# A change to a kernel

A Trainium2 kernel in raw Bass. Each change is traced through the code before it is run; then its result is given, and at the end why.

## The inputs

From the reference program:

~~~python
kernel_name = 'mk_recurrent_d1_jaxref_r8_c5c083'
~~~

The reference program's inputs, by name, type and shape:

~~~text
L0_attn_query: float32 [16, 256, 128]
L0_attn_W_qkv: float32 [384, 128]
L0_attn_b_qkv: float32 [384]
L0_attn_W_out: float32 [128, 128]
L0_attn_b_out: float32 [128]
L0_attn_weight_q: float32 [16, 3, 8]
L0_attn_weight_v: float32 [16, 3, 8]
L0_ffn_gate_W: float32 [128, 8]
L0_ffn_gate_b: float32 [8]
L0_ffn_W1: float32 [8, 128, 256]
L0_ffn_b1: float32 [8, 256]
L0_ffn_W2: float32 [8, 256, 128]
L0_ffn_b2: float32 [8, 128]
L0_ffn_ln_gamma: float32 [128]
L0_ffn_ln_beta: float32 [128]
~~~

## The kernel

This version passes the check below. Parts that the changes do not touch are left out, as marked.

~~~python
from contextlib import ExitStack
import numpy as np
import concourse.bass as bass
from concourse import mybir
F32 = mybir.dt.float32
BF16 = mybir.dt.bfloat16
I32 = mybir.dt.int32
U32 = mybir.dt.uint32
ALU = mybir.AluOpType
ACT = mybir.ActivationFunctionType
AX_X = mybir.AxisListType.X
P = 128
E = 8
H = 256
TOKENS = 16 * 256
TILES = TOKENS // P
GT = 8
GROUPS = TILES // GT
ST = 4
STEPS = TILES // ST
K = 2
REG = TOKENS + P
ROWS = (E + 1) * REG
EXPERT_TILES = TILES - 1 + E
RING = 8
NORM_V = (5, 2, 2, 2)
BEFORE = 4
BETWEEN = 5
LN_GROUPS = ((0, 1), (1, GROUPS))
PAIR = 2
TABLE = 48
PADS = 12
W1_COLS = H + 2
ROW1 = P + 4
ROW2 = 2 * P + 2
NOWHERE = 1.0e6
EPS = 1e-5
C1 = 0.7071067811865476
# ... lines 39 to 52 left out
LEVELS = ((0, 16), (16, 32), (32, 64), (64, 128))
def consts():
    pad1 = np.zeros((P, ROW1), np.float32)
    pad1[:, P] = pad1[:, P + 3] = NOWHERE
    pad2 = np.zeros((P, ROW2), np.float32)
    pad2[:, 2 * P + 1] = NOWHERE
    p, t = np.arange(P), np.arange(TILES)
    line = np.concatenate([np.arange(E), np.tile(np.arange(E) * REG, K),
                           np.tril(np.ones((E, E))).ravel(), np.arange(EXPERT_TILES)]).astype(np.float32)
    square = {"identity": np.eye(P), "haar": haar_matrix(), "before": np.triu(np.ones((P, P)), 1),
              "tok": t[None, :] * P + p[:, None], "lines": np.tile(line, (P, 1))}
    return {"consts": np.concatenate([np.asarray(v, np.float32) for v in square.values()], axis=1),
            "haar_t": np.ascontiguousarray(haar_matrix().T), "pad1": pad1, "pad2": pad2}
def build(nc, io, out):
    ctx = ExitStack()
    with ctx:
        def sb(name, shape, dt=F32):
            return ctx.enter_context(nc.sbuf_tensor(name, shape, dt))
        def sem(name):
            return ctx.enter_context(nc.semaphore(name))
        rows1_dram = nc.dram_tensor("rows1", [ROWS, ROW1], F32).ap()
        rows2_dram = nc.dram_tensor("rows2", [ROWS, ROW2], F32).ap()
        z_dram = nc.dram_tensor("z_by_token", [TOKENS, P], F32).ap()
        b2_dram = nc.dram_tensor("b2_parts", [3, E, P], BF16).ap()
# ... lines 77 to 84 left out
        before = sb("before_sb", [P, P], BF16)
        ones = sb("ones", [P, P], BF16)
        LINE = E + K * E + E * E + EXPERT_TILES
# ... lines 88 to 95 left out
        pad1, pad2 = sb("pad1_sb", [P, ROW1]), sb("pad2_sb", [P, ROW2])
        eps_col = sb("eps_col", [P, 1])
        warm = sb("warm", [P, 1])
# ... lines 99 to 126 left out
        carry = sb("carry", [P, K * E])
# ... lines 128 to 136 left out
        past_n = sb("past_n", [1, K, EXPERT_TILES, E])
        t_expert = sb("t_expert", [1, K, EXPERT_TILES])
        t_start = sb("t_start", [1, K, EXPERT_TILES])
        t_row = sb("t_row", [1, K, EXPERT_TILES])
        table_row = sb("table_row", [1, K * TABLE], I32)
        table_expert = sb("table_expert", [1, K * TABLE], I32)
        pad_at = sb("pad_at", [1, K * PADS], I32)
        row_in = [sb(f"row_in_{j}", [P, ROW2]) for j in range(RING)]
        row_out = [sb(f"row_out_{j}", [P, ROW2]) for j in range(RING)]
        place = [sb(f"place_{j}", [P, 1], I32) for j in range(RING)]
        et = [sb(f"et_{b}", [P, P]) for b in range(2)]
        hid = [sb(f"hid_{b}", [P, 2 * P]) for b in range(2)]
        res = [sb(f"res_{b}", [P, P]) for b in range(2)]
# ... lines 150 to 155 left out
        bank = [ctx.enter_context(nc.psum_tensor(f"bank{i}", [P, 512], F32)) for i in range(8)]
        ps_x, ps_lg, ps_rk, ps_q, ps_v, ps_y, ps_s = bank[0:2], bank[2], bank[3], bank[4], bank[5], bank[6], bank[7]
# ... lines 158 to 161 left out
        late_in = sem("late_in")
        b_in = sem("b_in")
        zeroed = sem("zeroed")
# ... lines 165 to 188 left out
        rank_psum = sem("rank_psum")
        places_done = sem("places_done")
        carry_done = sem("carry_done")
        chosen_done = sem("chosen_done")
        slots_done = sem("slots_done")
        meta_done = sem("meta_done")
        sent = [[sem(f"sent_{b}_{t}") for t in range(GT)] for b in range(GROUPS)]
        hx_psum = sem("hx_psum")
        hx_sbuf = sem("hx_sbuf")
        q_psum = sem("q_psum")
        v_psum = sem("v_psum")
        qw_done = sem("qw_done")
        prod_done = sem("prod_done")
# ... lines 202 to 204 left out
        s_sbuf = sem("s_sbuf")
        table_step = sem("table_step")
        table_done = sem("table_done")
        pads_known = sem("pads_known")
        pads1 = sem("pads1")
        pads2 = sem("pads2")
# ... lines 211 to 225 left out
                    self.stats = sem(f"p{k}_stats")
                    self.moments = sem(f"p{k}_moments")
                    self.std = sem(f"p{k}_std")
                    self.rstd = sem(f"p{k}_rstd")
                    self.cent = sem(f"p{k}_cent")
        passes = [Pass(0), Pass(1)]
        z_in = [sem(f"z_in_{n}") for n in range(STEPS)]
        silu_done = sem("silu_done")
        gated = sem("gated")
        out_done = sem("out_done")
        out_stored = sem("out_stored")
        query_v = io["query"].rearrange("b l d -> (b l) d").rearrange("(t p) d -> p t d", p=P)
        out_v = out.rearrange("b l d -> (b l) d").rearrange("(t p) d -> p t d", p=P)
        z_v = z_dram.rearrange("(t p) d -> p t d", p=P)
        def cols(ap, t, n=1):
            return ap[:, t * P:(t + n) * P]
        def by_tile(ap, n):
            return ap.rearrange("p (t c) -> p t c", t=n)
        def entries(eng, table, k, first, n):
            top = (E - 1) if table is table_expert else E * REG
            width = PADS if table is pad_at else TABLE
            _, values = nc.values_load_multi_w_load_instructions(
                table[0:1, bass.ds(first + k * width, n)], engines=[eng.engine], min_val=0, max_val=top,
                skip_runtime_bounds_check_because="VectorE clamps every entry to this range")
            return values
        def fill(eng, k, dst, pad, done):
            for at in entries(eng, pad_at, k, 0, E + 1):
                eng.dma_start(dst[bass.ds(at, P), :], pad[:, :]).then_inc(done, 16)
        def tiles(eng, first, end, step, table=None, k=0, ahead=0):
            def turn(t0, i, n):
                loaded = []
                def entry(j):
                    if not loaded:
                        loaded.extend(entries(eng, table, k, t0 + ahead, n))
                    return loaded[j]
                for j in range(n):
                    step(t0 + j, i + (first + j) // RING, (first + j) % RING, lambda j=j: entry(j))
            loops = (end - first) // RING
            with eng.Fori(0, loops) as i:
                turn(i * RING + first, i, RING)
            rest = first + loops * RING
            if rest < end:
                turn(rest, loops, end - rest)
        block = ctx.enter_context(nc.Block())
        @block.sync
        def _(sp):
            for u in range(2):
                sp.dma_start(by_tile(cols(x, u * ST, ST), ST), query_v[:, u * ST:(u + 1) * ST, :]).then_inc(x_in[u], 16)
            for g in range(1, GROUPS):
                sp.dma_start(by_tile(cols(x, g * GT, GT), GT), query_v[:, g * GT:(g + 1) * GT, :])\
                    .then_inc(x_in[g + 1], 16)
            loads = [(wq[:, :], io["wq_t"]), (wv[:, :], io["wv_t"]), (wo[:, :], io["wo_t"]),
                     (haar_t[:, :], io["haar_t"]), (att_cols[:, :], io["att_cols"]),
                     (vectors_bc[:, :], io["vectors"].rearrange("(a n) -> a n", a=1).to_broadcast([P, 3 * P]))]
            for dst, src in loads:
                sp.dma_start(dst, src).then_inc(att_in, 16)
            sp.dma_start(b2_row[:, :], io["b2"]).then_inc(b_in, 16)
            late = [(w2[:, :].rearrange("p (e c d) -> p e c d", e=E, c=2),
                     io["w2"].rearrange("e (c p) d -> p e c d", p=P)),
                    (w1_all[:, :].rearrange("p (e h) -> p e h", e=E)[:, :, 0:H], io["w1"].rearrange("e p h -> p e h")),
                    (w1_all[:, :].rearrange("p (e h) -> p e h", e=E)[:, :, H:W1_COLS], io["b1"]),
                    (pad1[:, :], io["pad1"]), (pad2[:, :], io["pad2"])]
            for dst, src in late:
                sp.dma_start(dst, src).then_inc(late_in, 16)
            sp.wait_ge(b_parts, 5)
            for k in range(3):
                sp.dma_start(b2_dram[k], b2_part[:, k, :]).then_inc(b_stored, 16)
            sp.wait_ge(b_stored, 48)
            sp.wait_ge(zeroed, 1)
            sp.dma_start(b2[0:3, :], b2_dram.rearrange("k e n -> k (e n)")).then_inc(b_loaded, 16)
            sp.wait_ge(pads_known, 2)
            sp.wait_ge(late_in, 16 * 5)
            fill(sp, 0, rows1_dram, pad1, pads1)
            fill(sp, 1, rows2_dram, pad2, pads2)
            for ps in passes:
                src, width = (rows1_dram, ROW1) if ps.k == 0 else (rows2_dram, ROW2)
                def load_rows(t, turn, j, row):
                    sp.dma_start(row_in[j][:, 0:width], src[bass.ds(row, P), :]).then_inc(ps.rows_in[j], 16)
                sp.wait_ge(table_done, ps.k + 1)
                first = entries(sp, table_row, ps.k, 0, RING)
                if ps.k == 0:
                    for g in range(GROUPS):
                        for t in range(GT):
                            sp.wait_ge(sent[g][t], 16)
                    sp.wait_ge(pads1, 16 * (E + 1))
                else:
                    for j in range(RING):
                        sp.wait_ge(passes[0].sent[j], 16 * len(range(j, EXPERT_TILES, RING)))
                    sp.wait_ge(pads2, 16 * (E + 1))
                    sp.wait_ge(passes[0].row_read, EXPERT_TILES)
                for t, row in enumerate(first):
                    load_rows(t, 0, t, row)
                def step(t, turn, j, row):
                    row = row()
                    sp.wait_ge(ps.row_read, t - RING + 1)
                    load_rows(t, turn, j, row)
                tiles(sp, RING, EXPERT_TILES, step, table_row, ps.k)
            for j in range(RING):
                sp.wait_ge(passes[1].sent[j], 16 * len(range(j, EXPERT_TILES, RING)))
            for n in range(STEPS):
                sp.dma_start(by_tile(cols(z, n * ST, ST), ST), z_v[:, n * ST:(n + 1) * ST, :]).then_inc(z_in[n], 16)
            for n in range(STEPS):
                sp.wait_ge(out_done, n + 1)
                sp.dma_start(out_v[:, n * ST:(n + 1) * ST, :], by_tile(cols(z, n * ST, ST), ST))\
                    .then_inc(out_stored, 16)
            sp.wait_ge(out_stored, 16 * STEPS)
        @block.gpsimd
        def _(pool):
            pool.memset(b2[:, :].bitcast(I32), 0).then_inc(zeroed, 1)
            pool.memset(ones[:, :], 1.0).then_inc(zeroed, 1)
            pool.memset(eps_col[:, :], EPS).then_inc(zeroed, 1)
            for g in range(GROUPS):
                pool.wait_ge(meta_done, g + 1)
                for t in range(GT):
                    pool.indirect_dma_start(
                        out=rows1_dram[:, :], out_offset=bass.IndirectOffsetOnAxis(ap=slot1[g][:, t:t + 1], axis=0),
                        in_=rows[g][:, t, :], in_offset=None,
                        bounds_check=ROWS - 1, oob_is_err=False).then_inc(sent[g][t], 16)
            for ps in passes:
                dst, width, last = (rows2_dram, ROW2, ROWS - 1) if ps.k == 0 else (z_dram, P, TOKENS - 1)
                def step(t, turn, j, _):
                    pool.wait_ge(ps.row_done, t + 1)
                    pool.sem_inc(ps.scattering, 1)
                    pool.indirect_dma_start(
                        out=dst[:, :], out_offset=bass.IndirectOffsetOnAxis(ap=place[j][:, 0:1], axis=0),
                        in_=row_out[j][:, 0:width], in_offset=None,
                        bounds_check=last, oob_is_err=False).then_inc(ps.sent[j], 16)
                tiles(pool, 0, EXPERT_TILES, step)
        @block.tensor
        def _(pe):
            def transposes(g):
                for u in range(2):
                    if g > u:
                        pe.wait_ge(hx_sbuf, g - (g - 1 - u) % 2)
                    for t in range(ST):
                        at = ST * u + t
                        if at < NORM_V[g]:
                            pe.wait_ge(xn_done, sum(NORM_V[:g]) + at + 1)
                        else:
                            pe.wait_ge(xn_act, GT * g + at + 1 - sum(NORM_V[:g + 1]))
                        mm = pe.transpose(cols(ps_x[u], t), rows[g][:, ST * u + t, 0:P], ident[:, :])
                    mm.then_inc(xt_psum, 1)
            def gate(g):
                if g:
                    pe.wait_ge(logits_sbuf, g)
                for u in range(2):
                    pe.wait_ge(xt_sbuf, 2 * g + u + 1)
                    for t in range(ST):
                        at = (ST * u + t) * E
                        mm = pe.matmul(ps_lg[:, at:at + E], cols(xt[u], t), gw[:, :], start=True, stop=True)
                mm.then_inc(logits_psum, 1)
            def haar_coefs(n):
                if n < GROUPS:
                    pe.wait_ge(xt_sbuf, 2 * n + n % 2 + 1)
                if n >= 2:
                    pe.wait_ge(hx_sbuf, n - 1)
                for t in range(ST):
                    at = ST * n + t
                    mm = pe.matmul(cols(ps_x[n % 2], t), rows[at // GT][:, at % GT, 0:P], haar[:, :],
                                   start=True, stop=True)
                mm.then_inc(hx_psum, 1)
            def ranks(g):
                pe.wait_ge(onehot_done, g + 1)
                if g:
                    pe.wait_ge(carry_done, g)
                    pe.wait_ge(places_done, g)
                oh = onehot[:, :, :, :].rearrange("p t k e -> p t (k e)")
                n = K * E
                for t in range(GT):
                    pe.matmul(ps_rk[:, GT * n:GT * n + n], ones[:, :], oh[:, t, :], start=(t == 0), stop=(t == GT - 1))
                mm = pe.matmul(ps_rk[:, 0:GT * n], before[:, :], oh.rearrange("p t n -> p (t n)"),
                               start=True, stop=False, skip_group_check=True)
                for t in range(GT - 1):
                    later = GT - 1 - t
                    mm = pe.matmul(ps_rk[:, (t + 1) * n:GT * n].rearrange("p (t n) -> p t n", t=later), ones[:, :],
                                   oh[:, t:t + 1, :].to_broadcast([P, later, n]), start=False,
                                   stop=(t == GT - 2), skip_group_check=True)
                mm.then_inc(rank_psum, 1)
            def q_of(n):
                if n:
                    pe.wait_ge(qw_done, n)
                pe.wait_ge(hx_sbuf, n + 1)
                pe.matmul(ps_q[:, :], wq[:, :], hx[n][:, :], start=True, stop=True).then_inc(q_psum, 1)
            def v_of(n):
                if n:
                    pe.wait_ge(prod_done, n)
                pe.matmul(ps_v[:, :], wv[:, :], hx[n][:, :], start=True, stop=True).then_inc(v_psum, 1)
            def y_of(n):
                pe.wait_ge(prod_done, n + 1)
                if n:
                    pe.wait_ge(y_sbuf, n)
                for t in range(ST):
                    mm = pe.matmul(cols(ps_y, t), cols(prod[n % 2], t), wo[:, :], start=True, stop=True)
                mm.then_inc(y_psum, 1)
            def s_of(n):
                pe.wait_ge(y_sbuf, n + 1)
                if n:
                    pe.wait_ge(s_sbuf, n)
                pe.matmul(ps_s[:, :], haar_t[:, :], y_sb[n % 2][:, :], start=True, stop=True).then_inc(s_psum, 1)
            def attention(n):
                if n < STEPS:
                    q_of(n)
                if n:
                    y_of(n - 1)
                if n < STEPS:
                    v_of(n)
                if n:
                    s_of(n - 1)
                if n + GROUPS < STEPS:
                    haar_coefs(n + GROUPS)
            pe.wait_ge(const_in, 16)
            pe.wait_ge(gate_in, 16)
            for g in range(GROUPS):
                transposes(g)
                if g > 1:
                    ranks(g - 1)
                gate(g)
                haar_coefs(g)
                if g == 0:
                    pe.wait_ge(set_up, 1)
                    pe.wait_ge(zeroed, 3)
                    ranks(0)
            ranks(GROUPS - 1)
            pe.wait_ge(att_in, 16 * 6)
            for n in range(BEFORE):
                attention(n)
            pe.wait_ge(b_loaded, 16)
            pe.wait_ge(late_in, 16 * 5)
            pe.wait_ge(prod_done, BEFORE)
            pe.wait_ge(hx_sbuf, BEFORE + GROUPS)
            for ps in passes:
                def turn_rows(turn, j):
                    pe.wait_ge(ps.rows_in[j], 16 * (turn + 1))
                    pe.transpose(ps_t[j % 2][:, 0:P], row_in[j][:, 0:P], ident[:, :]).then_inc(ps.et_psum, 1)
                def layer1(t, j):
                    pe.wait_ge(ps.et_sbuf, t + 1)
                    for c in range(2):
                        mm = pe.matmul(cols(ps_h[j % 2], c), cols(w1[j % 4], c), et[j % 2][:, :], start=True, stop=True)
                    mm.then_inc(ps.hid_psum, 1)
                def layer2(t, j, expert, fresh=False):
                    pe.wait_ge(ps.hid_sbuf, t + 1)
                    if not fresh:
                        pe.wait_ge(ps.o_read, t - 1)
                    o = ps_o[j % 2][:, 0:P]
                    for c in range(2):
                        pe.matmul(o, cols(hid[j % 2], c), w2[:, bass.ds(expert * 2 * P + c * P, P)],
                                  start=(c == 0), stop=False)
                    pe.matmul(o, ones[:, :], b2[:, bass.ds(expert * P, P)],
                              start=False, stop=True).then_inc(ps.o_psum, 1)
                if ps.k == 1:
                    pe.wait_ge(passes[0].o_read, EXPERT_TILES)
                    for n in range(BEFORE, BETWEEN):
                        attention(n)
                    pe.wait_ge(prod_done, BETWEEN)
                    pe.wait_ge(hx_sbuf, min(BETWEEN + GROUPS, STEPS))
                pe.wait_ge(table_done, ps.k + 1)
                first = entries(pe, table_expert, ps.k, 0, 4)
# ... lines 483 to 486 left out
                for t in range(1, 3):
                    layer1(t, t)
                    turn_rows(0, t + 2)
                    layer2(t - 1, t - 1, first[t - 1], fresh=True)
                def step(t, turn, j, expert, ahead=True):
                    layer1(t, j)
                    if ahead:
                        turn_rows(turn + (j + 2) // RING, (j + 2) % RING)
                    layer2(t - 1, (j - 1) % RING, expert())
# ... lines 496 to 506 left out
        def _(act):
            act.dma_start(consts_sb[:, :], io["consts"]).then_inc(const_in, 16)
            act.dma_start(gw[:, :], io["gate_w"]).then_inc(gate_in, 16)
            act.dma_start(gb_bc[:, :], io["gate_b"].rearrange("(a n) -> a n", a=1).to_broadcast([P, E]))\
                .then_inc(gate_bias_in, 16)
            act.wait_ge(zeroed, 3)
            act.activation(warm[:, :], eps_col[:, 0:1], ACT.Sqrt)
            def deviations(n):
                act.wait_ge(moments_done, LN_GROUPS[n][1])
                t = slice(GT * LN_GROUPS[n][0], GT * LN_GROUPS[n][1])
                act.activation(dev[:, t], moments[:, t, 1], ACT.Sqrt, bias=eps_col[:, 0:1]).then_inc(dev_done, 1)
            def normalize(g):
                act.wait_ge(shift_done, [first < g + 1 for first, _ in LN_GROUPS].count(True))
                for t in range(NORM_V[g], GT):
                    at = GT * g + t
                    act.activation(rows[g][:, t, 0:P], cols(x, at), ACT.Identity,
                                   bias=shift[:, at:at + 1], scale=rstd[:, at:at + 1]).then_inc(xn_act, 1)
            def xt_copy(g):
                for u in range(2):
                    act.wait_ge(xt_psum, 2 * g + u + 1)
                    if g:
                        act.wait_ge(logits_psum, g)
                    act.activation(xt[u][:, :], ps_x[u][:, :], ACT.Copy).then_inc(xt_sbuf, 1)
            def hx_copy(n):
                act.wait_ge(hx_psum, n + 1)
                act.activation(hx[n][:, :], ps_x[n % 2][:, :], ACT.Copy).then_inc(hx_sbuf, 1)
            def exps(g):
                act.wait_ge(shifted_done, g + 1)
                if g:
                    act.wait_ge(weight1_done, 2 * g)
                act.activation(expd[:, :, :], shifted[:, :, :], ACT.Exp).then_inc(exp_done, 1)
# ... lines 538 to 551 left out
            def y_copy(n):
                act.wait_ge(y_psum, n + 1)
                if n >= 2:
                    act.wait_ge(s_psum, n - 1)
                act.activation(y_sb[n % 2][:, :], ps_y[:, :], ACT.Copy).then_inc(y_sbuf, 1)
            def attention(n):
                if n < STEPS:
                    qw_of(n)
                if n:
                    y_copy(n - 1)
                if n + GROUPS < STEPS:
                    hx_copy(n + GROUPS)
            deviations(0)
            normalize(0)
            xt_copy(0)
            hx_copy(0)
            deviations(1)
            exps(0)
            normalize(1)
            for g in range(1, GROUPS):
                xt_copy(g)
                if g > 1:
                    exps(g - 1)
                if g + 1 < GROUPS:
                    normalize(g + 1)
                hx_copy(g)
            exps(GROUPS - 1)
            act.wait_ge(set_up, 4)
            for n in range(BEFORE):
                attention(n)
            act.wait_ge(late_in, 16 * 5)
            act.wait_ge(table_done, 1)
            for ps in passes:
                def turned(t, j, expert):
                    act.activation(w1[j % 4][:, :], w1_all[:, bass.ds(expert * W1_COLS, W1_COLS)], ACT.Copy)
                    act.wait_ge(ps.et_psum, t + 1)
                    act.activation(et[j % 2][:, :], ps_t[j % 2][:, 0:P], ACT.Copy).then_inc(ps.et_sbuf, 1)
                def relu(t, j, fresh=False):
                    act.wait_ge(ps.hid_psum, t + 1)
                    if not fresh:
                        act.wait_ge(ps.o_psum, t - 1)
                    for c in range(2):
                        ins = act.activation(cols(hid[j % 2], c), cols(ps_h[j % 2], c), ACT.Relu,
                                             bias=w1[j % 4][:, H + c:H + c + 1])
                    ins.then_inc(ps.hid_sbuf, 1)
                def deviation(t, j, fresh=False):
                    act.wait_ge(ps.moments, t + 1)
                    if not fresh:
                        act.wait_ge(ps.rstd, t - 1)
                    act.activation(std2[j % 2][:, :], mv2[j % 2][:, 1:2], ACT.Sqrt, bias=eps_col[:, 0:1])\
                        .then_inc(ps.std, 1)
# ... lines 603 to 615 left out
                def step(t, turn, j, expert):
                    relu(t, j)
                    if expert is not None:
                        turned(t + 2, (j + 2) % RING, expert())
                    if ps.k == 1:
                        deviation(t - 2, (j - 2) % RING)
                tiles(act, 4, EXPERT_TILES - 2, step, table_expert, ps.k, ahead=2)
                for t in range(EXPERT_TILES - 2, EXPERT_TILES):
                    step(t, t // RING, t % RING, None)
                if ps.k == 1:
                    for t in range(EXPERT_TILES - 2, EXPERT_TILES):
                        deviation(t, t % RING)
            for n in range(BETWEEN, STEPS + 1):
                attention(n)
            act.activation(warm[:, :], eps_col[:, 0:1], ACT.Silu)
            for n in range(STEPS):
                act.wait_ge(z_in[n], 16)
                act.activation(cols(z, n * ST, ST), cols(z, n * ST, ST), ACT.Silu).then_inc(silu_done, 1)
        @block.vector
        def _(dve):
            def moments_of(g):
                dve.wait_ge(x_in[g + 1 if g else 0], 16)
                for t in range(GT * g, GT * g + GT):
                    if t == ST:
                        dve.wait_ge(x_in[1], 16)
                    ins = dve.bn_stats(stats[:, t, :], cols(x, t))
                ins.then_inc(stats_done, 1)
                dve.wait_ge(stats_done, g + 1)
                for t in range(GT * g, GT * g + GT):
                    ins = dve.bn_aggr(moments[:, t, :], stats[:, t, :])
                ins.then_inc(moments_done, 1)
            def rstd_of(n):
                t = slice(GT * LN_GROUPS[n][0], GT * LN_GROUPS[n][1])
                dve.wait_ge(dev_done, n + 1)
                dve.reciprocal(rstd[:, t], dev[:, t]).then_inc(rstd_done, 1)
                dve.wait_ge(rstd_done, n + 1)
                dve.scalar_tensor_tensor(shift[:, t], moments[:, t, 0], -1.0, rstd[:, t], ALU.mult, ALU.mult)\
                    .then_inc(shift_done, 1)
            def normalize(g):
                for t in range(NORM_V[g]):
                    at = GT * g + t
                    dve.tensor_scalar(rows[g][:, t, 0:P], cols(x, at), moments[:, at, 0:1],
                                      rstd[:, at:at + 1], ALU.subtract, ALU.mult).then_inc(xn_done, 1)
            def route(g):
                dve.wait_ge(logits_psum, g + 1)
                dve.tensor_tensor(logits[:, :, :], ps_lg[:, 0:GT * E].rearrange("p (t e) -> p t e", t=GT),
                                  gb_bc[:, None, :].to_broadcast([P, GT, E]), ALU.add).then_inc(logits_sbuf, 1)
                dve.wait_ge(logits_sbuf, g + 1)
                for t in range(GT):
                    ins = dve.max(top[:, t, :], logits[:, t, :])
                ins.then_inc(top_done, 1)
                dve.wait_ge(top_done, g + 1)
                for t in range(GT):
                    ins = dve.max_index(top_at[:, t, :], top[:, t, :], logits[:, t, :])
                ins.then_inc(top_at_done, 1)
                dve.tensor_tensor(shifted[:, :, 0:E], logits[:, :, :], top[:, :, 0:1].to_broadcast([P, GT, E]),
                                  ALU.subtract)
                dve.tensor_tensor(shifted[:, :, E], top[:, :, 1], top[:, :, 0], ALU.subtract)\
                    .then_inc(shifted_done, 1)
                dve.wait_ge(top_at_done, g + 1)
                if g:
                    dve.wait_ge(rank_psum, g)
                dve.tensor_tensor(onehot[:, :, :, :],
                                  iota_e[:, None, None, :].to_broadcast([P, GT, K, E]),
                                  top_at[:, :, 0:K][:, :, :, None].to_broadcast([P, GT, K, E]), ALU.is_equal)\
                    .then_inc(onehot_done, 1)
            def weights(g):
                dve.wait_ge(exp_done, g + 1)
                dve.tensor_reduce(total[:, :], expd[:, :, 0:E], AX_X, ALU.add).then_inc(total_done, 1)
                dve.wait_ge(total_done, g + 1)
                dve.reciprocal(rows[g][:, :, P + 1], total[:, :]).then_inc(weight1_done, 1)
                dve.wait_ge(weight1_done, 2 * g + 1)
                dve.tensor_tensor(rows[g][:, :, P + 2], expd[:, :, E], rows[g][:, :, P + 1], ALU.mult)\
                    .then_inc(weight1_done, 1)
            def place_rows(g):
                dve.wait_ge(rank_psum, g + 1)
                n = K * E
                dve.tensor_tensor(places[:, :, :], ps_rk[:, 0:GT * n].rearrange("p (t n) -> p t n", t=GT),
                                  carry[:, None, :].to_broadcast([P, GT, n]), ALU.add).then_inc(places_done, 1)
                dve.wait_ge(places_done, g + 1)
                dve.tensor_tensor(carry[:, :], carry[:, :], ps_rk[:, GT * n:GT * n + n], ALU.add)\
                    .then_inc(carry_done, 1)
                dve.tensor_tensor(chosen[:, :, :, :], places[:, :, :].rearrange("p t (k e) -> p t k e", k=K),
                                  onehot[:, :, :, :], ALU.mult).then_inc(chosen_done, 1)
                dve.wait_ge(chosen_done, g + 1)
                dve.tensor_reduce(slots[:, :, :], chosen[:, :, :, :], AX_X, ALU.add).then_inc(slots_done, 1)
                dve.tensor_copy(rows[g][:, :, P + 3], tok[:, g * GT:(g + 1) * GT])
                dve.wait_ge(slots_done, g + 1)
                dve.tensor_copy(rows[g][:, :, P], slots[:, :, 1])
                dve.tensor_copy(slot1[g][:, :], slots[:, :, 0]).then_inc(meta_done, 1)
            def attention(n):
                if n < STEPS:
                    dve.wait_ge(v_psum, n + 1)
                    dve.wait_ge(qw_done, n + 1)
                    if n >= 2:
                        dve.wait_ge(y_psum, n - 1)
                    v, q, o = (by_tile(a[:, :], ST) for a in (ps_v, qw[n % 2], prod[n % 2]))
                    b = LEVELS[0][1]
                    dve.scalar_tensor_tensor(o[:, :, 0:b], v[:, :, 0:b], att_scale[:, 1:2], q[:, :, 0:b],
                                             ALU.add, ALU.mult)
                    dve.tensor_tensor(o[:, :, b:P], v[:, :, b:P], q[:, :, b:P], ALU.mult).then_inc(prod_done, 1)
                if n:
                    dve.wait_ge(s_psum, n)
                    dve.tensor_tensor(by_tile(cols(s, (n - 1) * ST, ST), ST), by_tile(ps_s[:, :], ST),
                                      bo_bc[:, None, :].to_broadcast([P, ST, P]), ALU.add).then_inc(s_sbuf, 1)
            table_steps = [0]
            def table_next(ins):
                table_steps[0] += 1
                ins.then_inc(table_step, 1)
                dve.wait_ge(table_step, table_steps[0])
            def pad_places():
                dve.wait_ge(carry_done, GROUPS)
                dve.tensor_copy(pad_at[0:1, :].rearrange("a (k e) -> a k e", k=K)[:, :, 0:E],
                                carry[0:1, :].rearrange("a (k e) -> a k e", k=K)).then_inc(pads_known, 1)
                dve.memset(pad_at[0:1, :].rearrange("a (k e) -> a k e", k=K)[:, :, E:PADS], E * REG)\
                    .then_inc(pads_known, 1)
            def tile_counts():
                table_next(dve.tensor_tensor(counts[:, :], carry[0:1, :], region[0:1, :], ALU.subtract))
                table_next(dve.tensor_scalar(counts_i[:, :], counts[:, :], float(P - 1), None, ALU.add))
                table_next(dve.tensor_scalar(counts_i[:, :], counts_i[:, :], 7, None, ALU.logical_shift_right))
                table_next(dve.tensor_copy(n_tiles[:, :], counts_i[:, :]))
                for k in range(K):
                    nt = n_tiles[:, k * E:(k + 1) * E]
                    table_next(dve.tensor_tensor(tri[:, k, :, :], tril[0:1, :].rearrange("a (i j) -> a i j", i=E),
                                                 nt[:, None, :].to_broadcast([1, E, E]), ALU.mult))
                    table_next(dve.tensor_reduce(ends[:, k, :], tri[:, k, :, :], AX_X, ALU.add))
# ... lines 742 to 757 left out
            def set_up_attention():
                dve.wait_ge(att_in, 16 * 6)
                dve.tensor_tensor(att_scale[:, 2:5], att_cols[:, 2:5], att_cols[:, 5:8], ALU.mult).then_inc(set_up, 1)
                dve.tensor_scalar(att_scale[:, 1:2], att_cols[:, 1:2], 8 * C1 ** 3, None, ALU.mult)\
                    .then_inc(set_up, 1)
                dve.wait_ge(set_up, 3)
                dve.scalar_tensor_tensor(att_scale[:, 0:1], att_cols[:, 0:1], 8 * C1 ** 3, att_scale[:, 2:3],
                                         ALU.mult, ALU.mult).then_inc(set_up, 1)
            moments_of(0)
            rstd_of(0)
            normalize(0)
            dve.wait_ge(const_in, 16)
            dve.tensor_copy(before[:, :], before_f[:, :])
            dve.tensor_copy(carry[:, :], region).then_inc(set_up, 1)
            moments_of(1)
            moments_of(2)
            dve.wait_ge(gate_bias_in, 16)
            route(0)
            moments_of(3)
            rstd_of(1)
            for g in range(1, GROUPS):
                normalize(g)
            weights(0)
            place_rows(0)
            set_up_attention()
            dve.wait_ge(b_in, 16)
            dve.tensor_copy(b2_part[:, 0, :], b2_row[:, :]).then_inc(b_parts, 1)
            dve.wait_ge(b_parts, 1)
            dve.tensor_tensor(b2_rest[:, 0, :], b2_row[:, :], b2_part[:, 0, :], ALU.subtract).then_inc(b_parts, 1)
            dve.wait_ge(b_parts, 2)
            dve.tensor_copy(b2_part[:, 1, :], b2_rest[:, 0, :]).then_inc(b_parts, 1)
            dve.wait_ge(b_parts, 3)
            dve.tensor_tensor(b2_rest[:, 1, :], b2_rest[:, 0, :], b2_part[:, 1, :], ALU.subtract).then_inc(b_parts, 1)
            dve.wait_ge(b_parts, 4)
            dve.tensor_copy(b2_part[:, 2, :], b2_rest[:, 1, :]).then_inc(b_parts, 1)
            for g in range(1, GROUPS):
                route(g)
                weights(g)
                place_rows(g)
            pad_places()
            attention(0)
            tile_counts()
            attention(1)
            tile_table(0)
            for n in range(2, BEFORE):
                attention(n)
            tile_table(1)
            ps = passes[0]
            def step1(t, turn, j, _=None, fresh=False):
                a, b = row_in[j], row_out[j]
                if not fresh:
                    dve.wait_ge(ps.sent[j], 16 * turn)
                dve.wait_ge(ps.o_psum, t + 1)
                dve.tensor_copy(place[j][:, :], a[:, P:P + 1])
                eo = ps_o[j % 2][:, 0:P]
                dve.scalar_tensor_tensor(b[:, 0:P], eo, 0.5, a[:, 0:P], ALU.mult, ALU.add)
                dve.scalar_tensor_tensor(b[:, P:2 * P], eo, a[:, P + 1:P + 2], a[:, 0:P], ALU.mult, ALU.add)\
                    .then_inc(ps.o_read, 1)
                dve.tensor_copy(b[:, 2 * P:2 * P + 2], a[:, P + 2:P + 4]).then_inc(ps.row_read, 1)
# ... lines 817 to 822 left out
            def mix(t, j):
                c = j % 2
                dve.wait_ge(ps2.o_psum, t + 1)
                dve.scalar_tensor_tensor(res[c][:, :], ps_o[c][:, 0:P], row_in[j][:, 2 * P:2 * P + 1],
                                         row_in[j][:, P:2 * P], ALU.mult, ALU.add).then_inc(ps2.o_read, 1)
            def statistics(t, j):
                dve.wait_ge(ps2.o_read, t + 1)
                dve.bn_stats(st2[j % 2][:, :], res[j % 2][:, :]).then_inc(ps2.stats, 1)
            def spread(t, j):
                dve.bn_aggr(mv2[j % 2][:, :], st2[j % 2][:, :]).then_inc(ps2.moments, 1)
            def centre(t, j):
                dve.wait_ge(ps2.moments, t + 1)
                dve.scalar_tensor_tensor(cent[j % 4][:, :], res[j % 2][:, :], mv2[j % 2][:, 0:1], gamma_bc[:, :],
                                         ALU.subtract, ALU.mult).then_inc(ps2.cent, 1)
            def invert(t, j):
                dve.wait_ge(ps2.std, t + 1)
                dve.reciprocal(rstd2[j % 2][:, :], std2[j % 2][:, :]).then_inc(ps2.rstd, 1)
            def finish(t, j):
                dve.wait_ge(ps2.cent, t + 1)
                dve.wait_ge(ps2.rstd, t + 1)
                dve.scalar_tensor_tensor(row_out[j][:, 0:P], cent[j % 4][:, :], rstd2[j % 2][:, 0:1],
                                         beta_bc[:, :], ALU.mult, ALU.add).then_inc(ps2.row_done, 1)
            def token(t, turn, j, fresh):
                if fresh:
                    dve.wait_ge(passes[0].sent[j], 16 * len(range(j, EXPERT_TILES, RING)))
                else:
                    dve.wait_ge(ps2.sent[j], 16 * turn)
                dve.tensor_copy(place[j][:, :], row_in[j][:, 2 * P + 1:2 * P + 2]).then_inc(ps2.row_read, 1)
            def step2(t, turn, j, _=None, fresh=False, behind=2):
                j1, j2 = (j - 1) % RING, (j - 2) % RING
                mix(t, j)
# ... lines 854 to 863 left out
            for t in range(RING):
                step2(t, 0, t, fresh=True, behind=min(t, 2))
            tiles(dve, RING, EXPERT_TILES, step2)
            t = EXPERT_TILES
            centre(t - 1, (t - 1) % RING)
            for n in (t - 2, t - 1):
                invert(n, n % RING)
                finish(n, n % RING)
            for n in range(BETWEEN, STEPS + 1):
                attention(n)
            dve.wait_ge(s_sbuf, STEPS)
            for n in range(STEPS):
                dve.wait_ge(silu_done, n + 1)
                dve.tensor_tensor(cols(z, n * ST, ST), cols(z, n * ST, ST), cols(s, n * ST, ST), ALU.mult)\
                    .then_inc(gated, 1)
                dve.wait_ge(gated, n + 1)
                dve.tensor_tensor(cols(z, n * ST, ST), cols(z, n * ST, ST), cols(x, n * ST, ST), ALU.add)\
                    .then_inc(out_done, 1)
def kernel(L0_attn_query, L0_attn_W_qkv, L0_attn_b_qkv, L0_attn_W_out, L0_attn_b_out, L0_attn_weight_q,
           L0_attn_weight_v, L0_ffn_gate_W, L0_ffn_gate_b, L0_ffn_W1, L0_ffn_b1, L0_ffn_W2, L0_ffn_b2,
           L0_ffn_ln_gamma, L0_ffn_ln_beta):
    import concourse.bacc as bacc
    from concourse.bass_utils import run_bass_kernel_spmd
    a = np.asarray
    wqkv, bqkv = a(L0_attn_W_qkv), a(L0_attn_b_qkv)
    arrays = {
        "query": a(L0_attn_query),
        "wq_t": wqkv[0:P].T, "wv_t": wqkv[2 * P:3 * P].T, "wo_t": a(L0_attn_W_out).T,
        "att_cols": np.concatenate([bqkv[0:P, None], bqkv[2 * P:3 * P, None],
                                    a(L0_attn_weight_q).transpose(0, 2, 1).reshape(P, 3),
                                    a(L0_attn_weight_v).transpose(0, 2, 1).reshape(P, 3)], axis=1),
        "vectors": np.concatenate([a(L0_attn_b_out), a(L0_ffn_ln_gamma), a(L0_ffn_ln_beta)]),
        "gate_w": a(L0_ffn_gate_W), "gate_b": a(L0_ffn_gate_b),
        "w1": a(L0_ffn_W1), "w2": a(L0_ffn_W2),
        "b1": a(L0_ffn_b1).reshape(E, 2, P).transpose(2, 0, 1), "b2": a(L0_ffn_b2),
    }
    arrays.update(consts())
    arrays = {n: np.ascontiguousarray(v) for n, v in arrays.items()}
    nc = bacc.Bacc("TRN2", target_bir_lowering=False, num_devices=1)
    io = {n: nc.dram_tensor(f"in_{n}", v.shape, mybir.dt.from_np(v.dtype), kind="ExternalInput").ap()
          for n, v in arrays.items()}
    out = nc.dram_tensor("out", (16, 256, P), F32, kind="ExternalOutput").ap()
    build(nc, io, out)
    r = run_bass_kernel_spmd(nc, [{f"in_{n}": v for n, v in arrays.items()}], core_ids=[0])
    return r.results[0]["out"]
~~~

## The check

Each version is built for the chip and then run in the instruction-level simulator with its race detector on. The run must end, and the outputs must be finite and agree with the reference within bounds. A version can fail by a data race, a semaphore race, a deadlock, NaN or inf, wrong values, a read of memory that it has not written, or a refusal by the build. The simulator fills memory that was never written with NaN and refuses most reads of bytes that still belong to an earlier tile.

## Change 1, to the kernel above

~~~diff
--- before.py
+++ after.py
@@ -24,12 +24,14 @@
 EXPERT_TILES = TILES - 1 + E
 RING = 8
 NORM_V = (5, 2, 2, 2)
-BEFORE = 4
+BEFORE = 3
 BETWEEN = 5
-LN_GROUPS = ((0, 1), (1, GROUPS))
+WARM = (14, 4, 0)
+POOL_GATES = (1,5)
+GATE_FROM = 6
+LN_GROUPS = ((0, 1), (1, 2), (2, GROUPS))
 PAIR = 2
 TABLE = 48
-PADS = 12
 W1_COLS = H + 2
 ROW1 = P + 4
 ROW2 = 2 * P + 2
@@ -140,7 +142,7 @@
         t_row = sb("t_row", [1, K, EXPERT_TILES])
         table_row = sb("table_row", [1, K * TABLE], I32)
         table_expert = sb("table_expert", [1, K * TABLE], I32)
-        pad_at = sb("pad_at", [1, K * PADS], I32)
+        pad_at = sb("pad_at", [1, K * E], I32)
         row_in = [sb(f"row_in_{j}", [P, ROW2]) for j in range(RING)]
         row_out = [sb(f"row_out_{j}", [P, ROW2]) for j in range(RING)]
         place = [sb(f"place_{j}", [P, 1], I32) for j in range(RING)]
@@ -192,7 +194,7 @@
         chosen_done = sem("chosen_done")
         slots_done = sem("slots_done")
         meta_done = sem("meta_done")
-        sent = [[sem(f"sent_{b}_{t}") for t in range(GT)] for b in range(GROUPS)]
+        sent = [sem(f"sent_{b}") for b in range(GROUPS)]
         hx_psum = sem("hx_psum")
         hx_sbuf = sem("hx_sbuf")
         q_psum = sem("q_psum")
@@ -229,10 +231,18 @@
                     self.rstd = sem(f"p{k}_rstd")
                     self.cent = sem(f"p{k}_cent")
         passes = [Pass(0), Pass(1)]
+        def tail_order():
+            gated_steps = 0
+            for n in range(BETWEEN, STEPS + 1):
+                yield "attention", n
+                while n >= GATE_FROM and gated_steps < min(2 * (n - GATE_FROM + 1), n):
+                    yield "gate", gated_steps
+                    gated_steps += 1
+            for n in range(gated_steps, STEPS):
+                yield "gate", n
         z_in = [sem(f"z_in_{n}") for n in range(STEPS)]
         silu_done = sem("silu_done")
-        gated = sem("gated")
-        out_done = sem("out_done")
+        gated = [sem(f"gated_{n}") for n in range(STEPS)]
         out_stored = sem("out_stored")
         query_v = io["query"].rearrange("b l d -> (b l) d").rearrange("(t p) d -> p t d", p=P)
         out_v = out.rearrange("b l d -> (b l) d").rearrange("(t p) d -> p t d", p=P)
@@ -243,13 +253,13 @@
             return ap.rearrange("p (t c) -> p t c", t=n)
         def entries(eng, table, k, first, n):
             top = (E - 1) if table is table_expert else E * REG
-            width = PADS if table is pad_at else TABLE
+            width = E if table is pad_at else TABLE
             _, values = nc.values_load_multi_w_load_instructions(
                 table[0:1, bass.ds(first + k * width, n)], engines=[eng.engine], min_val=0, max_val=top,
                 skip_runtime_bounds_check_because="VectorE clamps every entry to this range")
             return values
         def fill(eng, k, dst, pad, done):
-            for at in entries(eng, pad_at, k, 0, E + 1):
+            for at in entries(eng, pad_at, k, 0, E):
                 eng.dma_start(dst[bass.ds(at, P), :], pad[:, :]).then_inc(done, 16)
         def tiles(eng, first, end, step, table=None, k=0, ahead=0):
             def turn(t0, i, n):
@@ -266,6 +276,14 @@
             rest = first + loops * RING
             if rest < end:
                 turn(rest, loops, end - rest)
+        def gate_step(eng, n):
+            eng.wait_ge(silu_done, n + 1)
+            eng.wait_ge(s_sbuf, n + 1)
+            eng.tensor_tensor(cols(z, n * ST, ST), cols(z, n * ST, ST), cols(s, n * ST, ST), ALU.mult)\
+                .then_inc(gated[n], 1)
+            eng.wait_ge(gated[n], 1)
+            eng.tensor_tensor(cols(z, n * ST, ST), cols(z, n * ST, ST), cols(x, n * ST, ST), ALU.add)\
+                .then_inc(gated[n], 1)
         block = ctx.enter_context(nc.Block())
         @block.sync
         def _(sp):
@@ -287,14 +305,16 @@
                     (pad1[:, :], io["pad1"]), (pad2[:, :], io["pad2"])]
             for dst, src in late:
                 sp.dma_start(dst, src).then_inc(late_in, 16)
+            sp.wait_ge(late_in, 16 * 5)
+            sp.dma_start(rows1_dram[E * REG:E * REG + P, :], pad1[:, :]).then_inc(pads1, 16)
+            sp.dma_start(rows2_dram[E * REG:E * REG + P, :], pad2[:, :]).then_inc(pads2, 16)
             sp.wait_ge(b_parts, 5)
             for k in range(3):
                 sp.dma_start(b2_dram[k], b2_part[:, k, :]).then_inc(b_stored, 16)
             sp.wait_ge(b_stored, 48)
             sp.wait_ge(zeroed, 1)
             sp.dma_start(b2[0:3, :], b2_dram.rearrange("k e n -> k (e n)")).then_inc(b_loaded, 16)
-            sp.wait_ge(pads_known, 2)
-            sp.wait_ge(late_in, 16 * 5)
+            sp.wait_ge(pads_known, 1)
             fill(sp, 0, rows1_dram, pad1, pads1)
             fill(sp, 1, rows2_dram, pad2, pads2)
             for ps in passes:
@@ -305,8 +325,7 @@
                 first = entries(sp, table_row, ps.k, 0, RING)
                 if ps.k == 0:
                     for g in range(GROUPS):
-                        for t in range(GT):
-                            sp.wait_ge(sent[g][t], 16)
+                        sp.wait_ge(sent[g], 16 * GT)
                     sp.wait_ge(pads1, 16 * (E + 1))
                 else:
                     for j in range(RING):
@@ -325,7 +344,7 @@
             for n in range(STEPS):
                 sp.dma_start(by_tile(cols(z, n * ST, ST), ST), z_v[:, n * ST:(n + 1) * ST, :]).then_inc(z_in[n], 16)
             for n in range(STEPS):
-                sp.wait_ge(out_done, n + 1)
+                sp.wait_ge(gated[n], 2)
                 sp.dma_start(out_v[:, n * ST:(n + 1) * ST, :], by_tile(cols(z, n * ST, ST), ST))\
                     .then_inc(out_stored, 16)
             sp.wait_ge(out_stored, 16 * STEPS)
@@ -340,7 +359,7 @@
                     pool.indirect_dma_start(
                         out=rows1_dram[:, :], out_offset=bass.IndirectOffsetOnAxis(ap=slot1[g][:, t:t + 1], axis=0),
                         in_=rows[g][:, t, :], in_offset=None,
-                        bounds_check=ROWS - 1, oob_is_err=False).then_inc(sent[g][t], 16)
+                        bounds_check=ROWS - 1, oob_is_err=False).then_inc(sent[g], 16)
             for ps in passes:
                 dst, width, last = (rows2_dram, ROW2, ROWS - 1) if ps.k == 0 else (z_dram, P, TOKENS - 1)
                 def step(t, turn, j, _):
@@ -351,6 +370,8 @@
                         in_=row_out[j][:, 0:width], in_offset=None,
                         bounds_check=last, oob_is_err=False).then_inc(ps.sent[j], 16)
                 tiles(pool, 0, EXPERT_TILES, step)
+            for n in POOL_GATES:
+                gate_step(pool, n)
         @block.tensor
         def _(pe):
             def transposes(g):
@@ -433,26 +454,29 @@
                     s_of(n - 1)
                 if n + GROUPS < STEPS:
                     haar_coefs(n + GROUPS)
+            def keep_warm(n):
+                for _ in range(n):
+                    pe.matmul(ps_s[:, :], ones[:, :], ones[:, None, :].to_broadcast([P, 4, P]), start=True, stop=True)
+            pe.wait_ge(zeroed, 3)
+            keep_warm(WARM[0])
             pe.wait_ge(const_in, 16)
             pe.wait_ge(gate_in, 16)
             for g in range(GROUPS):
                 transposes(g)
-                if g > 1:
-                    ranks(g - 1)
+                if g in (1, 2):
+                    keep_warm(WARM[g])
                 gate(g)
                 haar_coefs(g)
                 if g == 0:
                     pe.wait_ge(set_up, 1)
-                    pe.wait_ge(zeroed, 3)
-                    ranks(0)
-            ranks(GROUPS - 1)
+                ranks(g)
             pe.wait_ge(att_in, 16 * 6)
             for n in range(BEFORE):
                 attention(n)
             pe.wait_ge(b_loaded, 16)
             pe.wait_ge(late_in, 16 * 5)
             pe.wait_ge(prod_done, BEFORE)
-            pe.wait_ge(hx_sbuf, BEFORE + GROUPS)
+            pe.wait_ge(hx_sbuf, min(BEFORE + GROUPS, STEPS))
             for ps in passes:
                 def turn_rows(turn, j):
                     pe.wait_ge(ps.rows_in[j], 16 * (turn + 1))
@@ -564,17 +588,20 @@
             deviations(0)
             normalize(0)
             xt_copy(0)
+            deviations(1)
+            act.activation(warm[:, :], eps_col[:, 0:1], ACT.Exp)
             hx_copy(0)
-            deviations(1)
+            normalize(1)
             exps(0)
-            normalize(1)
-            for g in range(1, GROUPS):
+            xt_copy(1)
+            deviations(2)
+            act.activation(warm[:, :], eps_col[:, 0:1], ACT.Exp)
+            for g in range(2, GROUPS):
+                normalize(g)
+                hx_copy(g - 1)
+                exps(g - 1)
                 xt_copy(g)
-                if g > 1:
-                    exps(g - 1)
-                if g + 1 < GROUPS:
-                    normalize(g + 1)
-                hx_copy(g)
+            hx_copy(GROUPS - 1)
             exps(GROUPS - 1)
             act.wait_ge(set_up, 4)
             for n in range(BEFORE):
@@ -625,12 +652,13 @@
                 if ps.k == 1:
                     for t in range(EXPERT_TILES - 2, EXPERT_TILES):
                         deviation(t, t % RING)
-            for n in range(BETWEEN, STEPS + 1):
-                attention(n)
             act.activation(warm[:, :], eps_col[:, 0:1], ACT.Silu)
-            for n in range(STEPS):
-                act.wait_ge(z_in[n], 16)
-                act.activation(cols(z, n * ST, ST), cols(z, n * ST, ST), ACT.Silu).then_inc(silu_done, 1)
+            for what, n in tail_order():
+                if what == "attention":
+                    attention(n)
+                else:
+                    act.wait_ge(z_in[n], 16)
+                    act.activation(cols(z, n * ST, ST), cols(z, n * ST, ST), ACT.Silu).then_inc(silu_done, 1)
         @block.vector
         def _(dve):
             def moments_of(g):
@@ -725,10 +753,7 @@
                 dve.wait_ge(table_step, table_steps[0])
             def pad_places():
                 dve.wait_ge(carry_done, GROUPS)
-                dve.tensor_copy(pad_at[0:1, :].rearrange("a (k e) -> a k e", k=K)[:, :, 0:E],
-                                carry[0:1, :].rearrange("a (k e) -> a k e", k=K)).then_inc(pads_known, 1)
-                dve.memset(pad_at[0:1, :].rearrange("a (k e) -> a k e", k=K)[:, :, E:PADS], E * REG)\
-                    .then_inc(pads_known, 1)
+                dve.tensor_copy(pad_at[0:1, :], carry[0:1, :]).then_inc(pads_known, 1)
             def tile_counts():
                 table_next(dve.tensor_tensor(counts[:, :], carry[0:1, :], region[0:1, :], ALU.subtract))
                 table_next(dve.tensor_scalar(counts_i[:, :], counts[:, :], float(P - 1), None, ALU.add))
@@ -770,15 +795,20 @@
             dve.tensor_copy(before[:, :], before_f[:, :])
             dve.tensor_copy(carry[:, :], region).then_inc(set_up, 1)
             moments_of(1)
-            moments_of(2)
+            rstd_of(1)
+            normalize(1)
             dve.wait_ge(gate_bias_in, 16)
             route(0)
-            moments_of(3)
-            rstd_of(1)
-            for g in range(1, GROUPS):
-                normalize(g)
+            moments_of(2)
             weights(0)
             place_rows(0)
+            moments_of(3)
+            rstd_of(2)
+            for g in range(2, GROUPS):
+                normalize(g)
+            route(1)
+            weights(1)
+            place_rows(1)
             set_up_attention()
             dve.wait_ge(b_in, 16)
             dve.tensor_copy(b2_part[:, 0, :], b2_row[:, :]).then_inc(b_parts, 1)
@@ -790,7 +820,7 @@
             dve.tensor_tensor(b2_rest[:, 1, :], b2_rest[:, 0, :], b2_part[:, 1, :], ALU.subtract).then_inc(b_parts, 1)
             dve.wait_ge(b_parts, 4)
             dve.tensor_copy(b2_part[:, 2, :], b2_rest[:, 1, :]).then_inc(b_parts, 1)
-            for g in range(1, GROUPS):
+            for g in range(2, GROUPS):
                 route(g)
                 weights(g)
                 place_rows(g)
@@ -869,16 +899,11 @@
             for n in (t - 2, t - 1):
                 invert(n, n % RING)
                 finish(n, n % RING)
-            for n in range(BETWEEN, STEPS + 1):
-                attention(n)
-            dve.wait_ge(s_sbuf, STEPS)
-            for n in range(STEPS):
-                dve.wait_ge(silu_done, n + 1)
-                dve.tensor_tensor(cols(z, n * ST, ST), cols(z, n * ST, ST), cols(s, n * ST, ST), ALU.mult)\
-                    .then_inc(gated, 1)
-                dve.wait_ge(gated, n + 1)
-                dve.tensor_tensor(cols(z, n * ST, ST), cols(z, n * ST, ST), cols(x, n * ST, ST), ALU.add)\
-                    .then_inc(out_done, 1)
+            for what, n in tail_order():
+                if what == "attention":
+                    attention(n)
+                elif n not in POOL_GATES:
+                    gate_step(dve, n)
 def kernel(L0_attn_query, L0_attn_W_qkv, L0_attn_b_qkv, L0_attn_W_out, L0_attn_b_out, L0_attn_weight_q,
            L0_attn_weight_v, L0_ffn_gate_W, L0_ffn_gate_b, L0_ffn_W1, L0_ffn_b1, L0_ffn_W2, L0_ffn_b2,
            L0_ffn_ln_gamma, L0_ffn_ln_beta):
~~~

### Trace

1. Hunks in order.
 - Constants: BEFORE 4→3; WARM, POOL_GATES and GATE_FROM added; LN_GROUPS gets three entries; PADS removed.
 - `pad_at` becomes [1, 16]; `sent` becomes four semaphores instead of 32.
 - `tail_order` added; `gated` becomes eight semaphores; `out_done` removed.
 - `entries` and `fill`: width E, eight places. `gate_step` is new (z, s, x).
 - SP: early `late_in` wait, two static pad DMAs, `pads_known` 1, `sent[g]` 128, `gated[n]` 2.
 - Pool: scatter to `sent[g]`; gates 1 and 5 at its end.
 - PE: `keep_warm` on ps_s (bank 7); `ranks(g)` inside the loop; `hx_sbuf` minimum.
 - ACT: new prologue order, Exp warm-ups, interleaved tail.
 - DVE: single pad copy, new prologue order, interleaved tail.

2. Pads. `dve.tensor_copy(pad_at[0:1, :], carry[0:1, :]).then_inc(pads_known, 1)`: both sides are [1, 16] in (k e) order, so k=1 starts at column 8, which is what `first + k * width` reads with n = 8. `pads_known` reaches 1, and SP waits for 1. The ninth pad is now the static `rows1_dram[E * REG:E * REG + P, :]`: rows 33792 to 33919 of ROWS = 38016, in bounds. It reads pad1 after `late_in` 80, and five loads of 16 make 80. `pads1` collects 16 + 8·16 = 144 = `16 * (E + 1)`; `pads2` likewise.

3. Can the early pad collide with a scatter or a fill? REG = 4096 + 128. A fill for expert e starts at e·REG + count with count ≤ 4096 and ends at most at (e+1)·REG. For e = 7 that is 33792, the first row of the static pad, so they touch without overlap. Real rows lie below that too. The bytes are disjoint, and pass 0 reads only after `pads1` 144 and all `sent`.

4. `sent[g]`: eight scatters add 16 each, and SP waits `16 * GT` = 128, the total. The Trainium skill's DMA page warns that a shared semaphore's intermediate count identifies no single transfer; only the full total is awaited here, so every scatter has landed. No other printed wait uses the outer `sent`.

5. SP's `late_in` wait now precedes `b_parts`. Could that close a cycle? The five late loads wait for nothing, and DVE's `b_parts` chain does not need SP beyond loads already issued. No cycle.

6. `keep_warm`: 14 matmuls after `zeroed` 3, so `ones` (Pool memset) is written. Lhs and rhs are BF16, K = 128, N = 4·128 = 512, one bank, start and stop. The output is the 2-D `ps_s[:, :]`, the operand 3-D with a zero step; element counts agree at 512. Whether the builder compares ranks is not printed. The zero-step moving operand itself already occurs in `ranks`. Does anything read ps_s meanwhile? DVE first reads it in attention(1) after `s_psum` 1, incremented by `s_of(0)`, far later on PE. The tensor engine page states that matmuls complete in program order, and `s_of` has start=True, so the warm values are overwritten.

7. Prologue first trip. DVE: moments(0), rstd(0) with `dev_done` 1, normalize(0) giving `xn_done` 5. ACT normalize(0) gives `xn_act` 3. PE transposes(0) need `xn_done` 5 and `xn_act` 8+1−5… up to at=7: 0+7+1−5 = 3. Met. ACT xt_copy(0) sets `xt_sbuf` 2, then deviations(1) needs `moments_done` 2, which DVE reaches without ACT. rstd_of(1) gets `dev_done` 2, `shift_done` 2. PE gate(0), haar_coefs(0) (`xt_sbuf` 1), then ranks(0) needs `onehot_done` 1 from route(0), which needs `logits_psum` 1. ACT hx_copy(0), normalize(1) (`shift_done` 2), exps(0) (`shifted_done` 1). DVE weights(0) and place_rows(0) follow.

8. Does DVE's moments(3)/rstd_of(2) wait on itself through ACT? deviations(2) needs `moments_done` 4 and sits after xt_copy(1), which needs `xt_psum` 4 and `logits_psum` 1. transposes(1) need `hx_sbuf` 1, `xn_done` 7, `xn_act` 16−7 = 9 = 3+6. All come before DVE's rstd_of(2). DVE is past place_rows(0), so PE is past ranks(0). `dev_done` 3 arrives.

9. Middle trip. route(1) needs gate(1): `xt_sbuf` 4, `logits_sbuf` 1. weights(1) needs exps(1), after ACT normalize(2) (`shift_done` 3, from rstd_of(2)) and hx_copy(1) (`hx_psum` 2; haar_coefs(1) waits `xt_sbuf` 4). place_rows(1) needs ranks(1): `carry_done` 1, `places_done` 1. transposes(2) wait `hx_sbuf` 1 for u=0 and 2 for u=1, and hx_copy(1) precedes xt_copy(2) on ACT. Last trip: transposes(3) wait `hx_sbuf` 3 and 2; hx_copy(2) precedes xt_copy(3); ranks(2) needs only route(2), which needs gate(2). haar_coefs(3) waits `xt_sbuf` 8. Everything drains.

10. Buffer reuse under the new order. `shifted`: route(1) follows weights(0), which waited `exp_done` 1. `expd`: exps(g) waits `weight1_done` 2g. `onehot`: route waits `rank_psum` g. ps_lg: gate waits `logits_sbuf`. ps_x[0] in transposes(2): its last reader, xt_copy(1) u=0, is covered by gate(1)'s `xt_sbuf` 3. ps_rk: ranks wait carry and places. Each reuse has its wait.

11. LayerNorm grouping: normalize(1) on DVE follows rstd_of(1), whose own `rstd_done` 2 wait covers it; ACT's count for g=2,3 is 3. Slices 0:8, 8:16 and 16:32 cover all 32 tiles.

12. BEFORE = 3: PE runs attention(0..2), so haar_coefs 4, 5, 6 and `hx_sbuf` 7 = min(7, 8). Between passes n = 3, 4 gives haar 7 and the wait min(9, 8) = 8. The ACT and DVE between-pass attention is in left-out lines, as are ps_t, ps_h and ps_o; the printed uses all go by the constant name, and the PE waits scale with it.

13. Tail. `tail_order`: attention 5, 6, gates 0, 1, attention 7, gates 2, 3, attention 8, gates 4, 5, then 6, 7. attention(n) raises `s_sbuf` to n, so gate 5 after attention(8) has 8 ≥ 6. ACT's Silu(0) waits `z_in[0]`, which needs pass 1's scatters, fed by DVE `finish` before its tail. DVE attention(7) waits for ACT attention(7) behind Silu 0 and 1; those need only z loads. PE's tail attention lines are left out. No cycle among printed waits.

14. Pool gates: `eng.tensor_tensor` on SBUF FP32 only, no PSUM operand. Gate n waits `silu_done` n+1 (ACT wrote z) and `s_sbuf` n+1 (DVE wrote s); x was landed before DVE's `x_in` waits, which precede the `s_sbuf` increments. The add waits `gated[n]` 1, and partitions match, so the GPSIMD page's cross-core hazard is covered. DVE skips exactly 1 and 5. SP stores on `gated[n]` 2, both increments from one engine.

15. The extra Exp warm-ups write `warm` on ACT only, from initialised `eps_col`; no printed line reads `warm`.

16. Weighing: no printed line fails. The riskiest new access is Pool's read-modify-write of z, s and x, closed by `eng.wait_ge(s_sbuf, n + 1)` with `silu_done` and `gated[n]`. The remaining doubts are the 2-D output against a 3-D operand in `keep_warm` and the left-out between-pass lines. The forecast is a pass.

Verdict before the run: it passes the check (chance of passing: 86 in 100).

### Result

The version passed the check.

## Why change 1 passed

A near version deadlocked:

~~~text
DeadlockException: Deadlock detected!
simulate(): machine quiescent with 18 timeline(s) still parked — deadlock:
  core 0 I-1303: parked on SemWait { wait: SyncWait { sync_type: semaphore, id: 173, ant_name: Some("hx_sbuf"), wait_mode: sem_ge_imm, wait_value: Some(9), wait_reg: None }, receive_overhead_ns: 12 }
  core 0 I-2565: parked on SemWait { wait: SyncWait { sync_type: semaphore, id: 203, ant_name: Some("p0_et_psum"), wait_mode: sem_ge_imm, wait_value: Some(1), wait_reg: None }, receive_overhead_ns: 8 }
[cut]
~~~

From that version to this one (the hunks that bear on the fault; 19 others are left out):

~~~diff
--- before.py
+++ after.py
@@ -25,10 +25,12 @@
 RING = 8
 NORM_V = (5, 2, 2, 2)
-BEFORE = 5
+BEFORE = 3
 BETWEEN = 5
-LN_GROUPS = ((0, 1), (1, GROUPS))
+WARM = (14, 4, 0)
+POOL_GATES = (1,5)
+GATE_FROM = 6
+LN_GROUPS = ((0, 1), (1, 2), (2, GROUPS))
 PAIR = 2
 TABLE = 48
-PADS = 12
 W1_COLS = H + 2
 ROW1 = P + 4
@@ -453,5 +477,5 @@
             pe.wait_ge(late_in, 16 * 5)
             pe.wait_ge(prod_done, BEFORE)
-            pe.wait_ge(hx_sbuf, BEFORE + GROUPS)
+            pe.wait_ge(hx_sbuf, min(BEFORE + GROUPS, STEPS))
             for ps in passes:
                 def turn_rows(turn, j):
~~~

The riskiest spot is PE's wait after the early attention steps. `hx_sbuf` rises by one per `hx_copy`, and `if n + GROUPS < STEPS` allows only copies 0 to 7, so its final value is STEPS = 8. The prologue gives four, and attention(0) to attention(2) add copies 4, 5 and 6, making 7. The new wait is `min(BEFORE + GROUPS, STEPS)` = min(7, 8) = 7, which is reached. The later wait, `min(BETWEEN + GROUPS, STEPS)` = 8, is met by copy 7 in attention(3).

The near version had `BEFORE = 5` and an unclamped `pe.wait_ge(hx_sbuf, BEFORE + GROUPS)`, hence wait_value 9 in I-1303's message. No ninth increment exists, so PE stops before the passes. I-2565 on `p0_et_psum` >= 1 is then likely ACT's `turned`, waiting for a transpose that PE never issues.

Two lines differ there. With `BEFORE = 3` even the unclamped sum is 7. With the clamp, `BEFORE = 5` would ask for 8, which copies 0 to 7 supply (not run). The kernel before the change asked for exactly 8 with `BEFORE = 4`.

The deciding rule comes from code and message: a semaphore wait above the total of all increments never ends.

On a chip. No chip run of this version is shown, and a pass in the simulator leaves that open.

The trace in hindsight. The forecast was right. Step 12 decided it: it counted `hx_sbuf` 7 = min(7, 8), the very wait that the near version set to 9, and 8 = min(9, 8) for the later one. No step that carries the verdict is false, but three wordings are. In step 7, DVE does not reach `moments_done` 2 "without ACT": `rstd_of(0)` comes first and waits for `dev_done` 1 from ACT's `deviations(0)`. In step 9, `ranks(2)` does not need "only route(2)": it also waits for `carry_done` 2 and `places_done` 2, which `place_rows(1)` supplies before `route(2)`. In step 16, Pool's gate writes only z; it just reads s and x. The recount agrees for pads (16 + 8·16 = 144), `sent[g]` 128, `xn_act` 3 and 9, the `hx_sbuf` waits of transposes(2) and (3), and the `tail_order` sequence. The result settles step 6's doubt about a 2-D output against a 3-D operand in `keep_warm`: build and simulator accept it. Steps 12 and 13 leaned on left-out lines, the ACT and DVE attention between passes and PE's tail; the pass shows that these fit in the simulator.

To carry over. When a constant that sets how many pipeline steps run early is changed, recompute every wait built from it against the total number of increments, especially where the producer stops at a bound that the wait does not clamp to.
